# A change to a kernel

A Trainium2 kernel in raw Bass. Each change is traced through the code before it is run; then its result is given, and at the end why.

## The inputs

From the reference program:

~~~python
kernel_name = 'mk_flamingo_gated_d1_seqx_r8_c08aa6'
~~~

The reference program's inputs, by name, type and shape:

~~~text
x: float32 [128, 64, 128]
ctx_1024: float32 [128, 64, 128]
g_xattn: float32 [1]
g_ffn: float32 [1]
L0_ffn_router_w: float32 [8, 128]
L0_ffn_experts_bias: float32 [8]
L0_ffn_w1: float32 [8, 128, 256]
L0_ffn_w3: float32 [8, 128, 256]
L0_ffn_w2: float32 [8, 256, 128]
L0_ffn_sw1: float32 [1, 128, 256]
L0_ffn_sw3: float32 [1, 128, 256]
L0_ffn_sw2: float32 [1, 256, 128]
~~~

## The kernel

This version passes the check below. Parts that the changes do not touch are left out, as marked.

~~~python
import concourse.bass as bass
from concourse import mybir
from contextlib import ExitStack
def gated_attention_moe(nc, x, ctx_in, g_xattn, g_ffn, router_w, experts_bias, w1, w3, w2, sw1, sw3, sw2, out):
    fp32 = mybir.dt.float32
    bf16 = mybir.dt.bfloat16
    i32 = mybir.dt.int32
    ALU = mybir.AluOpType
    ACT = mybir.ActivationFunctionType
    X = mybir.AxisListType.X
    P = 128
    B, S, D = x.shape
    NH = 16
    HD = D // NH
    E, _, H = w1.shape
    HC = H // P
    K = 2
    T = 8
    CHUNK = T * P
    CHUNKS = B * S // CHUNK
    TOKEN_WORDS = CHUNK * D
    SCALE = float(HD) ** -0.5
    EPS = 1e-5
    NEG = -1e30
    ROUTED = K * T + E - 1
    HEAD = 3
    TAIL = ROUTED - HEAD
    BLOCKS = ROUTED + T
    FIRST = T + HEAD
    CAND = E * T
    SPARE = E - 1
    REGION = (CAND + SPARE) * P
    XR, YR = 6, 4
    XSLOTS = [len(range(j, ROUTED, XR)) for j in range(XR)]
    SLOTS = [len(range(j, ROUTED, YR)) for j in range(YR)]
    TURN, DOWN = 2, 3
    AHEAD = 2
    FETCH = 5
    LEAD = 12
    GATHERED = 7
    WIDTH = [(NH - g) * HD for g in range(NH)]
    START = [T * sum(WIDTH[:g]) for g in range(NH)]
    PAIRS = T * sum(WIDTH)
    POOL_DIAGS = [g for g in range(NH) if g in (1, 3, 5, 7, 9, 11, 13, 15)]
    DVE_DIAGS = [g for g in range(NH) if g not in POOL_DIAGS]
    def diagonal(g):
        return T * WIDTH[g] / 960 + .06
    FINISH = [("att", "dve", 1, 1.2), ("x1", "dve", 2, 1.3), ("ln2a", "dve", 3, 2.2), ("ln2b0", "act", 6, 0),
              ("ln2b1", "act", 7, 0), ("turn0", "pe", 7, .5), ("turned0", "act", 7, 0), ("turn1", "pe", 8, .5),
              ("turned1", "act", 8, 0), ("logit", "pe", 9, .3), ("top1", "dve", 10, 1.7), ("top2", "dve", 11, 1.7),
              ("rank", "pe", 12, .5), ("pos", "dve", 13, 1.9), ("seq", "pe", 14, .1), ("hit", "dve", 15, .5),
              ("table", "pe", 16, .1), ("tab", "dve", 17, .2)]
    ATTEND = [("ln1a", 2.2, 0, 0), ("ln1b0", 0, 0, 3), ("ln1b1", 0, 0, 4)]
    ATTEND += [(("qk", g), diagonal(g), 0, 5) for g in DVE_DIAGS]
    ATTEND += [(("score", g), diagonal(g), 0, 0) for g in DVE_DIAGS + POOL_DIAGS]
    ATTEND += [((name, half), 1.15, 0, 0) for name in ("max", "sub") for half in range(2)]
    ATTEND += [("exp", 0, 0, 0), (("sum", 0), 1.4, 0, 0), (("sum", 1), 1.4, 0, 0)]
    ATTEND += [(("pv", g), diagonal(g), .75 * diagonal(g), 0) for g in range(NH)]
    FINISH_DVE = [name for name, engine, _, _ in FINISH if engine == "dve"] + ["share"]
    FINISH_PE = [name for name, engine, _, _ in FINISH if engine == "pe"]
    ATTEND_UNITS = [name for name, _, _, _ in ATTEND if name not in ("ln1a", "ln1b0", "ln1b1", "exp")]
    COMBINE = [(("comb", t), 1.1) for t in range(0, T, 2)]
    def places(blocks, lead, finishes, attends, combines):
        blocks = [("", 0, 0)] * lead + blocks
        steps = len(blocks) + DOWN if blocks else 1
        at = {}
        spare_dve = [.35 * (lead <= k < len(blocks)) + .27 * (0 <= k - DOWN < len(blocks) and blocks[k - DOWN][0] == "s")
                     for k in range(steps)]
        spare_pe = [.86 * (lead <= k < len(blocks)) + .22 * (lead <= k - TURN < len(blocks)) + .43 * (lead <= k - DOWN < len(blocks)) +
                    .11 * is_routed(blocks, k + AHEAD) for k in range(steps)]
        for name, engine, turn, cost in FINISH if finishes else []:
            turn = min(turn, steps - 1)
            at[name] = turn
            if engine == "dve":
                spare_dve[turn] += cost
            elif engine == "pe":
                spare_pe[turn] += cost
        for n, (name, cost) in enumerate(COMBINE if combines else []):
            at[name] = min(TAIL + GATHERED + 2 * n, steps - 1)
            spare_dve[at[name]] += cost
        if attends:
            for pace in range(100, 10000, 5):
                k, place, dve, pe = 0, {}, 0.0, 0.0
                for name, cd, cp, first in ATTEND:
                    while k < min(first, steps - 1) or name not in ("ln1a", "ln1b0", "ln1b1") and max(dve + spare_dve[k] + cd / 2, pe + spare_pe[k] + cp / 2) > pace / 100:
                        dve = max(dve + spare_dve[k] - pace / 100, 0.0)
                        pe = max(pe + spare_pe[k] - pace / 100, 0.0)
                        k += 1
                        if k >= steps:
                            break
                    if k >= steps:
                        break
                    place[name] = k
                    dve += cd
                    pe += cp
                if len(place) == len(ATTEND):
                    break
            at.update(place)
        if finishes:
            at["dexp"] = at["exp"] if attends else at["pos"]
            at["share"] = max(at["dexp"] + 1, at["pos"]) if steps > 1 else 0
        return at
    def blocks_of(m, full=True):
        tail = [("r", 2, r) for r in range(HEAD, ROUTED)] if full else []
        head = ROUTED if m == CHUNKS else HEAD
        return tail + [("s", 1, t) for t in range(T)] + [("r", 1, r) for r in range(head)]
    def is_routed(blocks, k):
        return 0 <= k < len(blocks) and blocks[k][0] == "r"
    def copies(blocks, k):
        return 0 <= k - TURN < len(blocks) or is_routed(blocks, k + AHEAD)
    def copies_of(blocks):
        return sum(copies(blocks, k) for k in range(-AHEAD, len(blocks) + TURN))
    class Step:
        def __init__(self, i, h):
            self.i, self.h = i, h
            self.m = 2 * i + h
            m = self.m
            self.fixed = isinstance(m, int)
            early = self.fixed and m < 2
            self.attends = not self.fixed or m < CHUNKS
            self.blocks = [] if self.fixed and m in (0, CHUNKS + 1) else blocks_of(m if self.fixed else 2, not early)
            self.steps = len(self.blocks) + DOWN if self.blocks else 1
            self.combines = not early
            self.finishes = not self.fixed or 1 <= m <= CHUNKS
            self.lead = LEAD if self.fixed and m == 1 else 0
            self.at = places(self.blocks, self.lead, self.finishes, self.attends,
                             self.combines and not (self.fixed and m > CHUNKS))
            self.norm1 = 0 if self.fixed and m == 0 else 2 * m - 1
            self.norm2 = 2 * m if self.attends else 2 * m - 1
            self.buf1 = 0 if self.fixed and m == 0 else 1
            self.buf2 = 0 if self.attends else 1
            self.n0 = 0 if early else FIRST + (m - 2) * BLOCKS
            self.r0 = 0 if early else HEAD + (m - 2) * ROUTED
            self.s0 = 0 if early else (m - 1) * T
            self.c0 = 0 if early else copies_of(blocks_of(1, False)) + (m - 2) * copies_of(blocks_of(2))
        def units(self, k, names):
            return [u for u in names if self.at.get(u) == k]
        def chunk(self, back):
            return self.m - back
        def parity(self, back):
            return (self.h - back) % 2
        def order(self, back):
            return self.i + (self.h - back - self.parity(back)) // 2
        def copies_through(self, k):
            return self.c0 + sum(copies(self.blocks, j) for j in range(-AHEAD, k + 1))
        def routed_before(self, k):
            return self.r0 + sum(b[0] == "r" for b in self.blocks[:k])
        def shared_before(self, k):
            return self.s0 + sum(b[0] == "s" for b in self.blocks[:k])
    def need(eng, sem, count):
        if not isinstance(count, int) or count > 0:
            eng.wait_ge(sem, count)
# ... lines 153 to 155 left out
    rows_in = nc.dram_tensor("rows_in", [2 * REGION, D], fp32, kind="Internal").ap()
    rows_out = nc.dram_tensor("rows_out", [2 * REGION, D], fp32, kind="Internal").ap()
    def tokens(flat, at):
        return flat[bass.ds(at, TOKEN_WORDS)].rearrange("(p t d) -> p t d", p=P, t=T)
    stack = ExitStack()
    with stack:
        def sb(name, shape, dt=fp32):
            return stack.enter_context(nc.sbuf_tensor(name, shape, dt))
        def pb(name, shape):
            return stack.enter_context(nc.psum_tensor(name, shape, fp32))
        def sem(name):
            return stack.enter_context(nc.semaphore(name))
# ... lines 168 to 192 left out
        xt = sb("xt", [P, 2, T, D])
        ct = sb("ct", [P, 2, T, D])
# ... lines 195 to 201 left out
        xn1 = sb("xn1", [P, T, D])
        prod = sb("prod", [P, PAIRS])
        pv = sb("pv", [P, PAIRS])
# ... lines 205 to 210 left out
        x1 = sb("x1", [P, 2, T, D])
# ... lines 212 to 227 left out
        pos = sb("pos", [P, K * T], i32)
# ... lines 229 to 251 left out
        LOGIT = ps_l[:, 0:T * E].rearrange("p (t e) -> p t e", t=T)
        RANK = ps_l[:, T * E:2 * T * E].rearrange("p (t e) -> p t e", t=T)
        COUNT = ps_l[:, 2 * T * E:2 * T * E + E]
        SEQ = ps_l[:, 2 * T * E + E:2 * T * E + E + 1]
        TABLE = ps_l[0:1, 256:256 + 2 * ROUTED]
# ... lines 257 to 260 left out
        s_in = [s["in0"], s["in1"]]
# ... lines 262 to 264 left out
        s_ga = [sem(f"s_ga{t}") for t in range(T)]
        def diag(buf, g):
            return buf[:, START[g]:START[g] + T * WIDTH[g]]
        def tiled(ap, n):
            return ap.rearrange("p (t w) -> p t w", t=n)
        def paired(ap):
            return ap.rearrange("p (t q d) -> p t q d", t=T, d=HD)
        def by_head(ap):
            return ap.rearrange("p t (q d) -> p t q d", d=HD)
        block = stack.enter_context(nc.Block())
        @block.sync
        def _(sp):
            def load(at, h):
                sp.dma_start(xt[:, h], tokens(x_f, at)).then_inc(s_in[h], 16)
                sp.dma_start(ct[:, h], tokens(c_f, at)).then_inc(s_in[h], 16)
            load(0, 0)
            sp.dma_start(rw[:], router_w).then_inc(s["small"], 16)
            sp.dma_start(bias[:], experts_bias.partition_broadcast(P)).then_inc(s["small"], 16)
            load(TOKEN_WORDS, 1)
            sp.dma_start(w13[:, E, 0:H], sw1[0]).then_inc(s["w"], 16)
            sp.dma_start(w13[:, E, H:2 * H], sw3[0]).then_inc(s["w"], 16)
            sp.dma_start(w2s[:, E].rearrange("p (c d) -> p c d", c=HC), sw2[0].rearrange("(c p) d -> p c d", p=P))\
                .then_inc(s["w"], 16)
            sp.dma_start(w13[:, 0:E, 0:H], w1.rearrange("e d h -> d e h")).then_inc(s["w"], 16)
            sp.dma_start(w13[:, 0:E, H:2 * H], w3.rearrange("e d h -> d e h")).then_inc(s["w"], 16)
            for c in range(HC):
                sp.dma_start(w2s[:, 0:E, c * D:(c + 1) * D],
                             w2[:, c * P:(c + 1) * P, :].rearrange("e p d -> p e d")).then_inc(s["w"], 16)
            sp.wait_ge(s["ident0"], 4)
            sp.wait_ge(s_in[1], 32)
            sp.wait_ge(s["w"], 16 * (5 + HC))
            for buf in (rows_in, rows_out):
                sp.dma_start(buf.rearrange("(p n) d -> p n d", p=P),
                             empty[:].unsqueeze(1).broadcast_to([P, 2 * REGION // P, D])).then_inc(s["fill"], 16)
            def known(*counts):
                return [c if isinstance(c, int) else sp.to_reg(c) for c in counts]
            def step(st, more):
                blocks = st.blocks
                rows = {}
                def fetch(k):
                    kind, back, r = blocks[k]
                    if kind == "s":
                        return
                    par, chunk, j = st.parity(back), st.chunk(back), r % XR
                    made, scattered, turned = known(chunk + 1 if st.fixed else 1, 16 * K * T * (st.order(back) + 1),
                                                    ROUTED * chunk + (r - XR + 1 if r >= XR else 0) + 1)
                    if r == 0 and st.fixed:
                        sp.wait_ge(s["tab"], made)
                    row = sp.value_load(table[0:1, par, r:r + 1], min_val=0, max_val=CAND + SPARE - 1)
                    row = rows[k] = sp.snap(row * P + par * REGION)
                    sp.wait_ge(s_sc[par], scattered)
                    need(sp, s["xt"], turned)
                    sp.dma_start(xr[:, j], rows_in[bass.ds(row, P), :]).then_inc(s_xl[j], 16)
                def store(k):
                    kind, back, r = blocks[k]
                    if kind == "s":
                        return
                    par, chunk, j = st.parity(back), st.chunk(back), r % YR
                    row = rows.pop(k)
                    made, combined, made_next = known(ROUTED * chunk + r + 1, T * (chunk - 1) + 1, chunk + 2)
                    sp.wait_ge(s["yev"], made)
                    if r == 0:
                        need(sp, s["comb"], combined)
                    if r == ROUTED - 1 and not st.fixed:
                        sp.wait_ge(s["tab"], made_next)
                    sp.dma_start(rows_out[bass.ds(row, P), :], yr[:, j]).then_inc(s_ys[par][j], 16)
                for k in range(FETCH):
                    if k < len(blocks):
                        fetch(k)
                for k in range(st.steps):
                    if k + FETCH < len(blocks):
                        fetch(k + FETCH)
                    if 0 <= k - DOWN < len(blocks):
                        store(k - DOWN)
                    if k == 3 and more:
                        at = (st.m + 1) * TOKEN_WORDS
                        done, = known(st.m)
                        sp.wait_ge(s["x1"], done)
                        load(at, st.parity(1))
            step(Step(0, 1), True)
            with sp.Fori(1, CHUNKS // 2 - 1) as i:
                for h in range(2):
                    step(Step(i, h), True)
            step(Step(CHUNKS // 2 - 1, 0), True)
            step(Step(CHUNKS // 2 - 1, 1), False)
            step(Step(CHUNKS // 2, 0), False)
        @block.gpsimd
        def _(pool):
# ... lines 353 to 369 left out
            nc.gpsimd.iota(candf[:, 0:1], pattern=[[0, 1]], base=0, channel_multiplier=1,
                           allow_small_or_imprecise_dtypes=True).then_inc(s["cst"], 1)
            pool.wait_ge(s["ident0"], 4)
            nc.gpsimd.affine_select(out=ident[:], in_=ident[:], compare_op=ALU.not_equal, fill=1.0, base=0,
                                    pattern=[[-1, P]], channel_multiplier=1).then_inc(s["ident"], 1)
            nc.gpsimd.affine_select(out=below[:], in_=below[:], compare_op=ALU.is_ge, fill=0.0, base=-1,
                                    pattern=[[1, P]], channel_multiplier=-1).then_inc(s["ident"], 1)
            nc.gpsimd.affine_select(out=owner[:], in_=owner[:], compare_op=ALU.is_ge, fill=0.0, base=0,
                                    pattern=[[-T, E]], channel_multiplier=1).then_inc(s["ident"], 1)
            pool.wait_ge(s["ident"], 3)
            nc.gpsimd.affine_select(out=owner[:], in_=owner[:], compare_op=ALU.is_ge, fill=0.0, base=T - 1,
                                    pattern=[[T, E]], channel_multiplier=-1).then_inc(s["ident"], 1)
            pool.wait_ge(s["cst"], 11)
            def inv_std(n, buf):
                pool.wait_ge(s["mv"], T * (n + 1))
                need(pool, s["shift"], n)
                need(pool, s["xn"], T * (n - 1))
                nc.gpsimd.tensor_tensor(ve[:], mv[:, :, 1], eps[:], ALU.add).then_inc(s["ve"], 1)
                nc.gpsimd.tensor_tensor(nmean[:], mv[:, :, 0], minus[:], ALU.mult).then_inc(s["nm"], 1)
                pool.wait_ge(s["ve"], n + 1)
                nc.gpsimd.tensor_tensor(rstd[:, buf], ve[:], mhalf[:], ALU.pow).then_inc(s["rstd"], 1)
                pool.wait_ge(s["nm"], n + 1)
                pool.wait_ge(s["rstd"], n + 1)
                nc.gpsimd.tensor_tensor(shift[:, buf], nmean[:], rstd[:, buf], ALU.mult).then_inc(s["shift"], 1)
            def products(st):
                m = st.m
                pool.wait_ge(s["xn"], T * (st.norm1 + 1))
                need(pool, s["score"], NH * m)
                for g in POOL_DIAGS:
                    nc.gpsimd.tensor_tensor(tiled(diag(prod, g), T), xn1[:, :, g * HD:],
                                            ct[:, st.h, :, 0:WIDTH[g]], ALU.mult).then_inc(s["qkp"], 1)
            def scatter(st):
                par, c = st.parity(1), st.chunk(1)
                if st.fixed and c == 0:
                    pool.wait_ge(s["fill"], 32)
                pool.wait_ge(s["pos"], c + 1)
                pool.wait_ge(s["comb"], T * (c - 1) + 1) if not isinstance(c, int) or c > 0 else None
                pool.wait_ge(s["xt"], ROUTED * (c - 1) + 1) if not isinstance(c, int) or c > 0 else None
                nc.gpsimd.tensor_tensor(idx[:, par], pos[:], zeroi[:], ALU.add).then_inc(s["posi"], 1)
                pool.wait_ge(s["posi"], c + 1)
                nc.gpsimd.tensor_tensor(pause[:], zero[:, 0:1], zero[:, 1:2], ALU.add).then_inc(s["pause"], 1)
                for k in range(K):
                    for t in range(T):
                        pool.indirect_dma_start(
                            rows_in, bass.IndirectOffsetOnAxis(ap=idx[:, par, k * T + t:k * T + t + 1], axis=0),
                            xn2[:, t], None).then_inc(s_sc[par], 16)
            def gather(st):
                par, c = st.parity(2), st.chunk(2)
                pool.wait_ge(s["out"], 16 * (c + 1))
                for j in range(YR):
                    pool.wait_ge(s_ys[par][j], 16 * SLOTS[j] * (st.order(2) + 1))
                if st.fixed:
                    pool.wait_ge(s["pause2"], c)
                nc.gpsimd.tensor_tensor(pause2[:], zero[:, 0:1], zero[:, 1:2], ALU.add).then_inc(s["pause2"], 1)
                for t in range(T):
                    for k, dst in ((0, ya), (1, yb)):
                        pool.indirect_dma_start(
                            dst[:, t], None, rows_out,
                            bass.IndirectOffsetOnAxis(ap=idx[:, par, k * T + t:k * T + t + 1], axis=0))\
                            .then_inc(s_ga[t], 16)
            def step(st):
                if st.attends:
                    inv_std(st.norm1, st.buf1)
                if st.finishes:
                    inv_std(st.norm2, st.buf2)
                if st.attends:
                    products(st)
                if st.finishes:
                    scatter(st)
                if st.combines:
                    gather(st)
            step(Step(0, 0))
            step(Step(0, 1))
            with pool.Fori(1, CHUNKS // 2) as i:
                for h in range(2):
                    step(Step(i, h))
            step(Step(CHUNKS // 2, 0))
            step(Step(CHUNKS // 2, 1))
        @block.vector
        def _(dve):
            nc.vector.memset(sc[:], NEG).then_inc(s["route"], 1)
            nc.vector.memset(seq[:], 0.0).then_inc(s["comb"], 1)
            dve.wait_ge(s["cst"], 11)
# ... lines 453 to 473 left out
            dve.wait_ge(s["small"], 32)
            def norm_stats(src, n):
                for t in range(T):
                    nc.vector.bn_stats(stats[:, t, :], src[:, t, :]).then_inc(s["stats"], 1)
                dve.wait_ge(s["stats"], T * (n + 1))
                need(dve, s["shift"], n)
                nc.vector.memset(hold[:], 0.0).then_inc(s["hold"], 1)
                for t in range(T):
                    nc.vector.bn_aggr(mv[:, t, :], stats[:, t, :]).then_inc(s["mv"], 1)
            def over_e(ap):
                return ap.unsqueeze(2).broadcast_to([P, T, E])
            LINKS = 20
            def attend(st, unit):
                m, h = st.m, st.h
                ch = ct[:, h]
                name, g = unit if isinstance(unit, tuple) else (unit, None)
                part = slice(g * T // 2, (g + 1) * T // 2) if name in ("max", "sub", "sum") else None
                if name == "ln1a":
                    dve.wait_ge(s_in[h], 32 * (st.order(0) + 1))
                    need(dve, s["qkp"], len(POOL_DIAGS) * m)
                    norm_stats(xt[:, h], st.norm1)
                elif name == "qk":
                    if g == DVE_DIAGS[0]:
                        dve.wait_ge(s["xn"], T * (st.norm1 + 1))
                    nc.vector.tensor_tensor(tiled(diag(prod, g), T), xn1[:, :, g * HD:], ch[:, :, 0:WIDTH[g]],
                                            ALU.mult).then_inc(s["qkd"], 1)
                elif name == "score":
                    if g in DVE_DIAGS:
                        dve.wait_ge(s["qkd"], len(DVE_DIAGS) * m + DVE_DIAGS.index(g) + 1)
                    else:
                        dve.wait_ge(s["qkp"], len(POOL_DIAGS) * m + POOL_DIAGS.index(g) + 1)
                    nc.vector.tensor_reduce(sc[:, :, g:NH, g], paired(diag(prod, g)), X, ALU.add).then_inc(s["score"], 1)
                elif name == "max":
                    dve.wait_ge(s["score"], NH * (m + 1))
                    nc.vector.reduce_max(mx[:, part], sc[:, part], X).then_inc(s["mx"], 1)
                elif name == "sub":
                    dve.wait_ge(s["mx"], 2 * m + g + 1)
                    nc.vector.tensor_tensor(ex[:, part], sc[:, part], mx[:, part].unsqueeze(3).broadcast_to([P, T // 2, NH, NH]),
                                            ALU.subtract).then_inc(s["sub"], 1)
                elif name == "sum":
                    dve.wait_ge(s["exp"], 2 * m + g + 1)
                    nc.vector.reduce_sum(sm[:, part], ex[:, part], X).then_inc(s["sum"], 1)
                    dve.wait_ge(s["sum"], 2 * m + g + 1)
                    nc.vector.reciprocal(rs[:, part], sm[:, part]).then_inc(s["rs"], 1)
                elif name == "pv":
                    if g == 0:
                        need(dve, s["o"], m)
                        dve.wait_ge(s["exp"], 2 * m + 2)
                    nc.vector.tensor_tensor(paired(diag(pv, g)), by_head(ch)[:, :, 0:NH - g, :],
                                            ex[:, :, g:NH, g].unsqueeze(3).broadcast_to([P, T, NH - g, HD]),
                                            ALU.mult).then_inc(s["pv"], 1)
            def finish(st, unit):
                c, h = st.chunk(1), st.parity(1)
                base = R0 + LINKS * c
                def link(ins, n):
                    ins.then_inc(s["route"], 1)
                    dve.wait_ge(s["route"], base + n)
                def top(k, src):
                    link(nc.vector.reduce_max(m12[:, k], src[:], X), 2 + 6 * k)
                    link(nc.vector.tensor_tensor(eq[:], src[:], over_e(m12[:, k]), ALU.is_equal), 3 + 6 * k)
                    link(nc.vector.tensor_tensor(key[:], eq[:], rev[:].unsqueeze(1).broadcast_to([P, T, E]), ALU.mult), 4 + 6 * k)
                    link(nc.vector.reduce_max(kk[:, k], key[:], X), 5 + 6 * k)
                    link(nc.vector.tensor_tensor(oh[:, k], key[:], over_e(kk[:, k]), ALU.is_equal), 6 + 6 * k)
                if unit == "att":
                    dve.wait_ge(s["rs"], 2 * c + 2)
                    dve.wait_ge(s["o"], c + 1)
                    nc.vector.tensor_tensor(by_head(att[:]), by_head(ps_o[:]),
                                            rs[:].unsqueeze(3).broadcast_to([P, T, NH, HD]), ALU.mult).then_inc(s["att"], 1)
                elif unit == "x1":
                    dve.wait_ge(s["att"], c + 1)
                    nc.vector.scalar_tensor_tensor(x1[:, h], att[:], tg[:, 0:1], xt[:, h], ALU.mult, ALU.add)\
                        .then_inc(s["x1"], 1)
                elif unit == "ln2a":
                    dve.wait_ge(s["x1"], c + 1)
                    nc.vector.memset(hold[:], 0.0).then_inc(s["hold"], 1)
                    norm_stats(x1[:, h], st.norm2)
# ... lines 550 to 558 left out
                elif unit == "pos":
# ... lines 560 to 564 left out
                    link(nc.vector.reduce_sum(posr[:], posm[:].rearrange("p k t e -> p (k t) e"), X), 16)
                    nc.vector.tensor_copy(pos[:], posr[:]).then_inc(s["pos"], 1)
                    link(nc.vector.tensor_tensor(cnt[:], COUNT, owner[:], ALU.mult), 17)
                    link(nc.vector.reduce_sum(cnt1[:], cnt[:], X), 18)
# ... lines 569 to 577 left out
                elif unit == "share":
                    dve.wait_ge(s["dexp"], c + 1)
                    nc.vector.tensor_scalar(dd[:, 2], dd[:, 1], 1.0, None, ALU.add).then_inc(s["cw"], 1)
                    dve.wait_ge(s["cw"], 4 * c + 1)
# ... lines 582 to 586 left out
            def expert(st, k):
                blocks = st.blocks
                if 0 <= k < len(blocks):
                    n = st.n0 + k
                    dve.wait_ge(s["sil"], n + 1)
                    need(dve, s["et"], n - 2 if k >= 3 else st.n0)
                    nc.vector.tensor_tensor(eo[:, k % 3], sil[:, k % 2], ps_g[k % 2][:, H:], ALU.mult).then_inc(s["eo"], 1)
                j = k - DOWN
                if 0 <= j < len(blocks) and blocks[j][0] == "s":
                    t = blocks[j][2]
                    par = st.parity(1)
                    dve.wait_ge(s["y"], st.n0 + j + 1)
                    nc.vector.scalar_tensor_tensor(xo[:, par, t], ps_y[j % 2][:, 0:D], tg[:, 1:2], x1[:, par, t],
                                                   ALU.mult, ALU.add).then_inc(s["sh"], 1)
            def combine(st, t0):
                par, c = st.parity(2), st.chunk(2)
                dve.wait_ge(s["cw"], 4 * (c + 1))
                for t in (t0, t0 + 1):
                    dve.wait_ge(s_ga[t], 32 * (c + 1))
                    nc.vector.scalar_tensor_tensor(ya[:, t], ya[:, t], cw[:, par, 0, t:t + 1], xo[:, par, t],
                                                   ALU.mult, ALU.add).then_inc(s["part"], 1)
                for t in (t0, t0 + 1):
                    dve.wait_ge(s["part"], T * c + t + 1)
                    nc.vector.scalar_tensor_tensor(ya[:, t], yb[:, t], cw[:, par, 1, t:t + 1], ya[:, t],
                                                   ALU.mult, ALU.add).then_inc(s["comb"], 1)
            def step(st):
                for k in range(st.lead + st.steps):
                    expert(st, k - st.lead)
                    for unit in st.units(k, ["ln1a"]):
                        attend(st, unit)
                    for unit in st.units(k, FINISH_DVE):
                        finish(st, unit)
                    for unit in st.units(k, ATTEND_UNITS):
                        attend(st, unit)
                    for unit, _ in COMBINE:
                        if st.at.get(unit) == k:
                            combine(st, unit[1])
                if st.combines and not st.attends and st.m == CHUNKS + 1:
                    for t in range(0, T, 2):
                        combine(st, t)
            step(Step(0, 0))
            step(Step(0, 1))
            with dve.Fori(1, CHUNKS // 2) as i:
                for h in range(2):
                    step(Step(i, h))
            step(Step(CHUNKS // 2, 0))
            step(Step(CHUNKS // 2, 1))
        @block.scalar
        def _(act):
            act.dma_start(gate[:, 0:1], g_xattn.partition_broadcast(P)).then_inc(s["gates"], 16)
            act.dma_start(gate[:, 1:2], g_ffn.partition_broadcast(P)).then_inc(s["out"], 16)
            act.wait_ge(s["gates"], 16)
# ... lines 639 to 641 left out
            nc.scalar.copy(rwT[:], ps_e[:, 0:E]).then_inc(s["rwtc"], 1)
            def normalise(src, dst, n, buf, half):
                act.wait_ge(s["shift"], n + 1)
                for t in range(half * T // 2, (half + 1) * T // 2):
                    nc.scalar.activation(dst[:, t], src[:, t], ACT.Identity, bias=shift[:, buf, t:t + 1],
                                         scale=rstd[:, buf, t:t + 1]).then_inc(s["xn"], 1)
            def attend(st, unit):
                m = st.m
                if unit in ("ln1b0", "ln1b1"):
                    need(act, s["qkp"], len(POOL_DIAGS) * m)
                    need(act, s["qkd"], len(DVE_DIAGS) * m)
                    normalise(xt[:, st.h], xn1, st.norm1, st.buf1, unit == "ln1b1")
                elif unit == "exp":
                    for half in range(2):
                        act.wait_ge(s["sub"], 2 * m + half + 1)
                        part = slice(half * T // 2, (half + 1) * T // 2)
                        nc.scalar.activation(ex[:, part], ex[:, part], ACT.Exp, scale=SCALE).then_inc(s["exp"], 1)
            def finish(st, unit):
                c, back = st.chunk(1), 1
                if unit in ("ln2b0", "ln2b1"):
                    if not st.fixed or c > 0:
                        act.wait_ge(s_sc[st.parity(back + 1)], 16 * K * T * (st.order(back + 1) + 1))
                        act.wait_ge(s["xnt"], T * c)
                    normalise(x1[:, st.parity(back)], xn2, st.norm2, st.buf2, unit == "ln2b1")
                elif unit in ("turned0", "turned1"):
                    half = int(unit == "turned1")
                    need(act, s["gu"], st.n0)
                    act.wait_ge(s["xnt"], T * c + T // 2 * (half + 1))
                    nc.scalar.copy(xnT[:, half * T // 2:(half + 1) * T // 2], ps_x[:]).then_inc(s["xntc"], 1)
                elif unit == "dexp":
                    act.wait_ge(s["d"], c + 1)
                    nc.scalar.activation(dd[:, 1], dd[:, 0], ACT.Exp).then_inc(s["dexp"], 1)
            def result(st):
                c = st.chunk(2)
                at = c * TOKEN_WORDS
                at = at if st.fixed else act.snap(at)
                act.wait_ge(s["comb"], T * (c + 1) + 1)
                act.dma_start(tokens(o_f, at), ya[:]).then_inc(s["out"], 16)
            def expert(st, k):
                blocks = st.blocks
                if 0 <= k < len(blocks):
                    n = st.n0 + k
                    act.wait_ge(s["gu"], n + 1)
                    need(act, s["eo"], n - 1 if k >= 2 else st.n0)
                    nc.scalar.activation(sil[:, k % 2], ps_g[k % 2][:, 0:H], ACT.Silu).then_inc(s["sil"], 1)
                if copies(blocks, k):
                    first, last = HC * P, HC * P
                    if 0 <= k - TURN < len(blocks):
                        act.wait_ge(s["et"], st.n0 + k - TURN + 1)
                        first = 0
                    if is_routed(blocks, k + AHEAD):
                        act.wait_ge(s["xt"], st.routed_before(k + AHEAD) + 2)
                        last += P
                    need(act, s["gu"], st.n0 + min(max(k, 0), len(blocks)))
                    need(act, s["y"], st.n0 + max(k - DOWN - 1, 0))
                    nc.scalar.copy(turned[:, k % 3, first:last], ps_e[:, first:last]).then_inc(s["turned"], 1)
                j = k - DOWN
                if 0 <= j < len(blocks) and blocks[j][0] == "r":
                    _, back, r = blocks[j]
                    par = st.parity(back)
                    act.wait_ge(s["y"], st.n0 + j + 1)
                    if r >= YR:
                        act.wait_ge(s_ys[par][r % YR], 16 * (SLOTS[r % YR] * st.order(back) + r // YR))
                    else:
                        need(act, s_ys[1 - par][r % YR], 16 * SLOTS[r % YR] * (st.order(back + 1) + 1))
                    nc.scalar.copy(yr[:, r % YR], ps_y[j % 2][:, 0:D]).then_inc(s["yev"], 1)
            def step(st):
                for k in range(-AHEAD if st.blocks else 0, st.lead + st.steps):
                    expert(st, k - st.lead)
                    for unit in st.units(k, ["ln1b0", "ln1b1"]):
                        attend(st, unit)
                    for unit in st.units(k, ["ln2b0", "ln2b1", "turned0", "turned1"]):
                        finish(st, unit)
                    for unit in st.units(k, ["exp"]):
                        attend(st, unit)
                    for unit in st.units(k, ["dexp"]):
                        finish(st, unit)
                if st.combines:
                    result(st)
            step(Step(0, 0))
            step(Step(0, 1))
            with act.Fori(1, CHUNKS // 2) as i:
                for h in range(2):
                    step(Step(i, h))
            step(Step(CHUNKS // 2, 0))
            step(Step(CHUNKS // 2, 1))
            act.wait_ge(s["out"], 16 * (CHUNKS + 1))
        @block.tensor
        def _(pe):
            pe.wait_ge(s["ident"], 4)
            pe.wait_ge(s["cst"], 11)
            pe.wait_ge(s["small"], 32)
            nc.tensor.transpose(ps_e[:, 0:E], rw[:], ident[0:E, 0:E]).then_inc(s["rwt"], 1)
            pe.wait_ge(s["rwtc"], 1)
            nc.tensor.transpose(ps_e[:, 0:P], ident[:], ident[:]).then_inc(s["xt"], 1)
            def attend(st, g):
                m = st.m
                if g == 0:
                    need(pe, s["att"], m)
                pe.wait_ge(s["pv"], NH * m + g + 1)
                half = T // 2
                for n in range(2):
                    last = nc.tensor.matmul(ps_o[:, n * half:(n + 1) * half, g * HD:], ident[:],
                                            tiled(diag(pv, g), T)[:, n * half:(n + 1) * half, :],
                                            start=(g == 0), stop=(g == NH - 1))
                if g == NH - 1:
                    last.then_inc(s["o"], 1)
            def finish(st, unit):
                c = st.chunk(1)
                if unit in ("turn0", "turn1"):
                    half = int(unit == "turn1")
                    pe.wait_ge(s["xn"], T * st.norm2 + T // 2 * (half + 1))
                    need(pe, s["xntc"], 2 * c + half)
                    need(pe, s["tab"], c)
                    for t in range(half * T // 2, (half + 1) * T // 2):
                        nc.tensor.transpose(ps_x[:, t % (T // 2)], xn2[:, t, :], ident[:]).then_inc(s["xnt"], 1)
                elif unit == "logit":
                    pe.wait_ge(s["xntc"], 2 * c + 2)
                    for t in range(T):
                        last = nc.tensor.matmul(LOGIT[:, t], xnT[:, t], rwT[:], start=True, stop=True)
                    last.then_inc(s["logit"], 1)
                elif unit == "rank":
                    pe.wait_ge(s["mask"], c + 1)
                    nc.tensor.matmul(RANK, below[:], mask[:], start=True, stop=False)
                    for d in range(1, T):
                        nc.tensor.matmul(RANK[:, d:], ones[:], mask[:, 0:T - d], start=False, stop=(d == T - 1))
                    for t in range(T):
                        last = nc.tensor.matmul(COUNT, ones[:], mask[:, t], start=(t == 0), stop=(t == T - 1))
                    last.then_inc(s["rank"], 1)
                elif unit == "seq":
                    pe.wait_ge(s["used"], c + 1)
                    nc.tensor.matmul(SEQ, below[:], used[:], start=True, stop=True).then_inc(s["seqp"], 1)
                elif unit == "table":
                    pe.wait_ge(s["hit"], c + 1)
                    for n in range(2):
                        last = nc.tensor.matmul(TABLE[:, n * ROUTED:(n + 1) * ROUTED], cand[:, n:n + 1], hit[:],
                                                start=True, stop=True)
                    last.then_inc(s["tabp"], 1)
            def step(st):
                blocks = st.blocks
                which = {}
                def turn_rows(k):
                    _, back, r = blocks[k]
                    q = st.routed_before(k)
                    j = r % XR
                    pe.wait_ge(s_xl[j], 16 * (XSLOTS[j] * st.chunk(back) + r // XR + 1))
                    nc.tensor.transpose(ps_e[:, HC * P:], xr[:, j], ident[:]).then_inc(s["xt"], 1)
                def look_up(k):
                    _, back, r = blocks[k]
                    which[k] = pe.value_load(table[0:1, st.parity(back), ROUTED + r:ROUTED + r + 1], min_val=0, max_val=E)
                def weights(buf, k):
                    return buf[:, E] if blocks[k][0] == "s" else buf[:, bass.ds(which[k], 1)]
                def up(k):
                    n = st.n0 + k
                    if blocks[k][0] == "s":
                        rows = xnT[:, blocks[k][2]]
                        pe.wait_ge(s["xntc"], 2 * st.m)
                    else:
                        rows = turned[:, (k - AHEAD) % 3, HC * P:]
                        pe.wait_ge(s["turned"], st.copies_through(k - AHEAD))
                    need(pe, s["eo"], n - 1 if k >= 2 else st.n0)
                    if k + 1 < len(blocks) and blocks[k + 1][0] == "r" and blocks[k + 1][2] == 0:
                        pe.wait_ge(s["tab"], st.chunk(blocks[k + 1][1]) + 1)
                    nc.tensor.matmul(ps_g[k % 2][:], rows, weights(w13, k), start=True, stop=True).then_inc(s["gu"], 1)
                def turn(k):
                    n = st.n0 + k
                    pe.wait_ge(s["eo"], n + 1)
                    for c in range(HC):
                        last = nc.tensor.transpose(ps_e[:, c * P:(c + 1) * P], eo[:, k % 3, c * P:(c + 1) * P], ident[:])
                    last.then_inc(s["et"], 1)
# ... lines 812 to 828 left out
                for turn_no in range(-AHEAD if blocks else 0, st.lead + st.steps):
# ... lines 830 to 845 left out
                            attend(st, unit[1])
                    for unit in st.units(turn_no, FINISH_PE):
                        finish(st, unit)
            step(Step(0, 0))
            pe.wait_ge(s["w"], 16 * (5 + HC))
            step(Step(0, 1))
            with pe.Fori(1, CHUNKS // 2) as i:
                for h in range(2):
                    step(Step(i, h))
            step(Step(CHUNKS // 2, 0))
_INS = ["x", "ctx_1024", "g_xattn", "g_ffn", "L0_ffn_router_w", "L0_ffn_experts_bias", "L0_ffn_w1", "L0_ffn_w3",
        "L0_ffn_w2", "L0_ffn_sw1", "L0_ffn_sw3", "L0_ffn_sw2"]
def kernel(**inputs):
    import numpy as _np
    import concourse.bacc as _bacc
    from concourse import mybir as _mybir
# ... lines 862 to 864 left out
    for name in _INS:
        a = _np.ascontiguousarray(inputs[name])
        arrays[f"in_{name}"] = a
        args.append(nc.dram_tensor(f"in_{name}", a.shape, _mybir.dt.from_np(a.dtype), kind="ExternalInput").ap())
    shape = inputs["x"].shape
    args.append(nc.dram_tensor("out_0", shape, _mybir.dt.float32, kind="ExternalOutput").ap())
# ... lines 871 to 874 left out
~~~

## The check

Each version is built for the chip and then run in the instruction-level simulator with its race detector on. The run must end, and the outputs must be finite and agree with the reference within bounds. A version can fail by a data race, a semaphore race, a deadlock, NaN or inf, wrong values, a read of memory that it has not written, or a refusal by the build. The simulator fills memory that was never written with NaN and refuses most reads of bytes that still belong to an earlier tile.

## Change 1, to the kernel above

~~~diff
--- before.py
+++ after.py
@@ -43,6 +43,8 @@
     PAIRS = T * sum(WIDTH)
     POOL_DIAGS = [g for g in range(NH) if g in (1, 3, 5, 7, 9, 11, 13, 15)]
     DVE_DIAGS = [g for g in range(NH) if g not in POOL_DIAGS]
+    PV_COST = 1.2
+    QK_AFTER = 2
     def diagonal(g):
         return T * WIDTH[g] / 960 + .06
     FINISH = [("att", "dve", 1, 1.2), ("x1", "dve", 2, 1.3), ("ln2a", "dve", 3, 2.2), ("ln2b0", "act", 6, 0),
@@ -50,17 +52,20 @@
               ("turned1", "act", 8, 0), ("logit", "pe", 9, .3), ("top1", "dve", 10, 1.7), ("top2", "dve", 11, 1.7),
               ("rank", "pe", 12, .5), ("pos", "dve", 13, 1.9), ("seq", "pe", 14, .1), ("hit", "dve", 15, .5),
               ("table", "pe", 16, .1), ("tab", "dve", 17, .2)]
-    ATTEND = [("ln1a", 2.2, 0, 0), ("ln1b0", 0, 0, 3), ("ln1b1", 0, 0, 4)]
-    ATTEND += [(("qk", g), diagonal(g), 0, 5) for g in DVE_DIAGS]
-    ATTEND += [(("score", g), diagonal(g), 0, 0) for g in DVE_DIAGS + POOL_DIAGS]
-    ATTEND += [((name, half), 1.15, 0, 0) for name in ("max", "sub") for half in range(2)]
-    ATTEND += [("exp", 0, 0, 0), (("sum", 0), 1.4, 0, 0), (("sum", 1), 1.4, 0, 0)]
-    ATTEND += [(("pv", g), diagonal(g), .75 * diagonal(g), 0) for g in range(NH)]
+    ATTEND = [(("score", g), diagonal(g), 0) for g in DVE_DIAGS + POOL_DIAGS]
+    ATTEND += [((name, half), 1.15, 0) for name in ("max", "sub") for half in range(2)]
+    ATTEND += [("exp", 0, 0), ("ln1a", 2.2, 0), (("sum", 0), 1.4, 0), (("sum", 1), 1.4, 0)]
+    for g in range(NH):
+        ATTEND += [(("pv", g), diagonal(g), PV_COST * diagonal(g))]
+        if QK_AFTER <= g < QK_AFTER + len(DVE_DIAGS):
+            early = DVE_DIAGS[g - QK_AFTER]
+            ATTEND += [(("qk", early), diagonal(early), 0)]
+    NEXT = ["ln1a"] + [("qk", g) for g in DVE_DIAGS]
     FINISH_DVE = [name for name, engine, _, _ in FINISH if engine == "dve"] + ["share"]
     FINISH_PE = [name for name, engine, _, _ in FINISH if engine == "pe"]
-    ATTEND_UNITS = [name for name, _, _, _ in ATTEND if name not in ("ln1a", "ln1b0", "ln1b1", "exp")]
+    ATTEND_UNITS = [name for name, _, _ in ATTEND if name != "exp"]
     COMBINE = [(("comb", t), 1.1) for t in range(0, T, 2)]
-    def places(blocks, lead, finishes, attends, combines):
+    def places(blocks, lead, finishes, attends, nexts, combines):
         blocks = [("", 0, 0)] * lead + blocks
         steps = len(blocks) + DOWN if blocks else 1
         at = {}
@@ -81,8 +86,10 @@
         if attends:
             for pace in range(100, 10000, 5):
                 k, place, dve, pe = 0, {}, 0.0, 0.0
-                for name, cd, cp, first in ATTEND:
-                    while k < min(first, steps - 1) or name not in ("ln1a", "ln1b0", "ln1b1") and max(dve + spare_dve[k] + cd / 2, pe + spare_pe[k] + cp / 2) > pace / 100:
+                units = [u for u in ATTEND if nexts or u[0] not in NEXT]
+                for name, cd, cp in units:
+                    first = place["ln1a"] + 4 if name[0] == "qk" else at["ln2b1"] if name == "ln1a" and finishes else 0
+                    while k < min(first, steps - 1) or max(dve + spare_dve[k] + cd / 2, pe + spare_pe[k] + cp / 2) > pace / 100:
                         dve = max(dve + spare_dve[k] - pace / 100, 0.0)
                         pe = max(pe + spare_pe[k] - pace / 100, 0.0)
                         k += 1
@@ -93,11 +100,14 @@
                     place[name] = k
                     dve += cd
                     pe += cp
-                if len(place) == len(ATTEND):
+                if len(place) == len(units):
                     break
             at.update(place)
+            if nexts:
+                at["ln1b0"] = min(at["ln1a"] + 2, steps - 1)
+                at["ln1b1"] = min(at["ln1a"] + 3, steps - 1)
         if finishes:
-            at["dexp"] = at["exp"] if attends else at["pos"]
+            at["dexp"] = max(at["exp"], at["top2"]) if attends else at["pos"]
             at["share"] = max(at["dexp"] + 1, at["pos"]) if steps > 1 else 0
         return at
     def blocks_of(m, full=True):
@@ -118,16 +128,17 @@
             self.fixed = isinstance(m, int)
             early = self.fixed and m < 2
             self.attends = not self.fixed or m < CHUNKS
-            self.blocks = [] if self.fixed and m in (0, CHUNKS + 1) else blocks_of(m if self.fixed else 2, not early)
+            self.blocks = [] if self.fixed and m in (-1, 0, CHUNKS + 1) else blocks_of(m if self.fixed else 2, not early)
             self.steps = len(self.blocks) + DOWN if self.blocks else 1
             self.combines = not early
             self.finishes = not self.fixed or 1 <= m <= CHUNKS
+            self.nexts = not self.fixed or m < CHUNKS - 1
             self.lead = LEAD if self.fixed and m == 1 else 0
-            self.at = places(self.blocks, self.lead, self.finishes, self.attends,
+            self.at = places(self.blocks, self.lead, self.finishes, self.attends, self.nexts,
                              self.combines and not (self.fixed and m > CHUNKS))
-            self.norm1 = 0 if self.fixed and m == 0 else 2 * m - 1
+            self.norm1 = 0 if self.fixed and m < 0 else 2 * m + 1
+            self.buf1 = 0 if self.fixed and m < 0 else 1
             self.norm2 = 2 * m if self.attends else 2 * m - 1
-            self.buf1 = 0 if self.fixed and m == 0 else 1
             self.buf2 = 0 if self.attends else 1
             self.n0 = 0 if early else FIRST + (m - 2) * BLOCKS
             self.r0 = 0 if early else HEAD + (m - 2) * ROUTED
@@ -391,11 +402,12 @@
                 pool.wait_ge(s["nm"], n + 1)
                 pool.wait_ge(s["rstd"], n + 1)
                 nc.gpsimd.tensor_tensor(shift[:, buf], nmean[:], rstd[:, buf], ALU.mult).then_inc(s["shift"], 1)
-            def products(st):
+            def products(st, diags):
                 m = st.m
-                pool.wait_ge(s["xn"], T * (st.norm1 + 1))
-                need(pool, s["score"], NH * m)
-                for g in POOL_DIAGS:
+                if diags[0] == POOL_DIAGS[0]:
+                    pool.wait_ge(s["xn"], T * (2 * m if not st.fixed or m > 0 else 1))
+                    need(pool, s["score"], NH * m)
+                for g in diags:
                     nc.gpsimd.tensor_tensor(tiled(diag(prod, g), T), xn1[:, :, g * HD:],
                                             ct[:, st.h, :, 0:WIDTH[g]], ALU.mult).then_inc(s["qkp"], 1)
             def scatter(st):
@@ -429,20 +441,25 @@
                             .then_inc(s_ga[t], 16)
             def step(st):
                 if st.attends:
-                    inv_std(st.norm1, st.buf1)
+                    products(st, POOL_DIAGS[:2])
                 if st.finishes:
                     inv_std(st.norm2, st.buf2)
                 if st.attends:
-                    products(st)
+                    products(st, POOL_DIAGS[2:])
+                if st.nexts:
+                    inv_std(st.norm1, st.buf1)
                 if st.finishes:
                     scatter(st)
                 if st.combines:
                     gather(st)
+            inv_std(0, 0)
             step(Step(0, 0))
             step(Step(0, 1))
-            with pool.Fori(1, CHUNKS // 2) as i:
+            with pool.Fori(1, CHUNKS // 2 - 1) as i:
                 for h in range(2):
                     step(Step(i, h))
+            step(Step(CHUNKS // 2 - 1, 0))
+            step(Step(CHUNKS // 2 - 1, 1))
             step(Step(CHUNKS // 2, 0))
             step(Step(CHUNKS // 2, 1))
         @block.vector
@@ -486,16 +503,16 @@
             def attend(st, unit):
                 m, h = st.m, st.h
                 ch = ct[:, h]
+                nh = st.parity(-1)
                 name, g = unit if isinstance(unit, tuple) else (unit, None)
                 part = slice(g * T // 2, (g + 1) * T // 2) if name in ("max", "sub", "sum") else None
                 if name == "ln1a":
-                    dve.wait_ge(s_in[h], 32 * (st.order(0) + 1))
-                    need(dve, s["qkp"], len(POOL_DIAGS) * m)
-                    norm_stats(xt[:, h], st.norm1)
+                    dve.wait_ge(s_in[nh], 32 * (st.order(-1) + 1))
+                    norm_stats(xt[:, nh], st.norm1)
                 elif name == "qk":
                     if g == DVE_DIAGS[0]:
                         dve.wait_ge(s["xn"], T * (st.norm1 + 1))
-                    nc.vector.tensor_tensor(tiled(diag(prod, g), T), xn1[:, :, g * HD:], ch[:, :, 0:WIDTH[g]],
+                    nc.vector.tensor_tensor(tiled(diag(prod, g), T), xn1[:, :, g * HD:], ct[:, nh, :, 0:WIDTH[g]],
                                             ALU.mult).then_inc(s["qkd"], 1)
                 elif name == "score":
                     if g in DVE_DIAGS:
@@ -612,8 +629,6 @@
             def step(st):
                 for k in range(st.lead + st.steps):
                     expert(st, k - st.lead)
-                    for unit in st.units(k, ["ln1a"]):
-                        attend(st, unit)
                     for unit in st.units(k, FINISH_DVE):
                         finish(st, unit)
                     for unit in st.units(k, ATTEND_UNITS):
@@ -624,11 +639,15 @@
                 if st.combines and not st.attends and st.m == CHUNKS + 1:
                     for t in range(0, T, 2):
                         combine(st, t)
+            for unit in NEXT:
+                attend(Step(-1, 1), unit)
             step(Step(0, 0))
             step(Step(0, 1))
-            with dve.Fori(1, CHUNKS // 2) as i:
+            with dve.Fori(1, CHUNKS // 2 - 1) as i:
                 for h in range(2):
                     step(Step(i, h))
+            step(Step(CHUNKS // 2 - 1, 0))
+            step(Step(CHUNKS // 2 - 1, 1))
             step(Step(CHUNKS // 2, 0))
             step(Step(CHUNKS // 2, 1))
         @block.scalar
@@ -648,9 +667,9 @@
             def attend(st, unit):
                 m = st.m
                 if unit in ("ln1b0", "ln1b1"):
-                    need(act, s["qkp"], len(POOL_DIAGS) * m)
-                    need(act, s["qkd"], len(DVE_DIAGS) * m)
-                    normalise(xt[:, st.h], xn1, st.norm1, st.buf1, unit == "ln1b1")
+                    need(act, s["qkp"], len(POOL_DIAGS) * (m + 1))
+                    need(act, s["qkd"], len(DVE_DIAGS) * (m + 1))
+                    normalise(xt[:, st.parity(-1)], xn1, st.norm1, st.buf1, unit == "ln1b1")
                 elif unit == "exp":
                     for half in range(2):
                         act.wait_ge(s["sub"], 2 * m + half + 1)
@@ -708,21 +727,25 @@
             def step(st):
                 for k in range(-AHEAD if st.blocks else 0, st.lead + st.steps):
                     expert(st, k - st.lead)
-                    for unit in st.units(k, ["ln1b0", "ln1b1"]):
-                        attend(st, unit)
                     for unit in st.units(k, ["ln2b0", "ln2b1", "turned0", "turned1"]):
                         finish(st, unit)
                     for unit in st.units(k, ["exp"]):
                         attend(st, unit)
                     for unit in st.units(k, ["dexp"]):
                         finish(st, unit)
+                    for unit in st.units(k, ["ln1b0", "ln1b1"]):
+                        attend(st, unit)
                 if st.combines:
                     result(st)
+            for unit in ("ln1b0", "ln1b1"):
+                attend(Step(-1, 1), unit)
             step(Step(0, 0))
             step(Step(0, 1))
-            with act.Fori(1, CHUNKS // 2) as i:
+            with act.Fori(1, CHUNKS // 2 - 1) as i:
                 for h in range(2):
                     step(Step(i, h))
+            step(Step(CHUNKS // 2 - 1, 0))
+            step(Step(CHUNKS // 2 - 1, 1))
             step(Step(CHUNKS // 2, 0))
             step(Step(CHUNKS // 2, 1))
             act.wait_ge(s["out"], 16 * (CHUNKS + 1))
@@ -849,9 +872,11 @@
             step(Step(0, 0))
             pe.wait_ge(s["w"], 16 * (5 + HC))
             step(Step(0, 1))
-            with pe.Fori(1, CHUNKS // 2) as i:
+            with pe.Fori(1, CHUNKS // 2 - 1) as i:
                 for h in range(2):
                     step(Step(i, h))
+            step(Step(CHUNKS // 2 - 1, 0))
+            step(Step(CHUNKS // 2 - 1, 1))
             step(Step(CHUNKS // 2, 0))
 _INS = ["x", "ctx_1024", "g_xattn", "g_ffn", "L0_ffn_router_w", "L0_ffn_experts_bias", "L0_ffn_w1", "L0_ffn_w3",
         "L0_ffn_w2", "L0_ffn_sw1", "L0_ffn_sw3", "L0_ffn_sw2"]
~~~

### Trace

1. The hunks, in diff order.
- Constants: `PV_COST`, `QK_AFTER`. `ATTEND` becomes triples and starts with the scores; `ln1a` follows `exp`, and `qk` units are mixed among the `pv` units. `NEXT` is new.
- `places`: a `nexts` argument, a new lower bound `first`, `ln1b0/1` set from `ln1a`, and `dexp` at `max(exp, top2)`.
- `Step`: m = -1 allowed, `nexts`, and `norm1 = 2m+1` with `buf1 = 1`.
- Pool: `products` split in two, `inv_std(norm1)` moved behind the products, one `inv_std(0, 0)` up front, last loop trip (two steps) peeled.
- DVE: `ln1a` and `qk` work on chunk m+1 through `nh`. The `qkp` wait leaves `ln1a`; the prelude runs `NEXT`.
- Act: `ln1b` counts use m+1, it runs last in a turn, and a prelude is added.
- Act and PE loops are peeled like SP's. Buffers touched: `xt`, `ct`, `xn1`, `prod`, `stats`, `mv`, `shift`, `rstd`. Semaphores touched include `s_in`, `xn`, `qkd`, `qkp`, `shift`.

2. Does `Step(-1, 1)` build? m = -1 gives blocks [], steps 1, finishes False, nexts True. `first` for `ln1a` is 0 because `finishes` is False. With D = 128 and HD = 8 (D as the 128-wide transposes imply), `PAIRS` is 8704 and total DVE cost about 35, PE about 12, so some pace below 100 fits everything into turn 0. `ln1b0 = min(2, 0) = 0`. `norm1` is 0 and `buf1` 0. `parity(-1)` is 0 and `order(-1)` is -1 + (1+1-0)//2 = 0, so `s_in[0] >= 32` is chunk 0's load. It builds.

3. Normalisation numbering. Prelude n = 0 (chunk 0). Step 0 has n = 1 (chunk 1). Step m has `norm2 = 2m` (chunk m-1), then `norm1 = 2m+1` (chunk m+1). Step C-1 has only 2C-2; step C has 2C-1 in buffer 1. No number is skipped and buffers alternate. DVE runs `ln2a` (turn 3) before `ln1a`, held to `at["ln2b1"]` = 7 or later. Pool calls the same order. Act has `ln2b` at 6 and 7 and `ln1b` at `ln1a`+2, +3. All three engines agree.

4. Are `mv` and `shift` protected now that `ln1a` lost `need(dve, s["qkp"], ...)`? `norm_stats` still has `need(dve, s["shift"], n)` before `bn_aggr`; shift n-1 comes after `ve`, `nm` and `rstd`. `shift[:, buf]` is rewritten under `need(pool, s["xn"], T * (n - 1))`, which covers user n-2. The lost wait guarded neither buffer.

5. Is `xn1` overwritten while products still read it? In step m Act writes chunk m+1 after `qkp >= 8(m+1)` and `qkd >= 8(m+1)`: every product of chunks 0..m. Pool reads chunk m after `xn >= T*2m`, which includes n = 2m-1, exactly chunk m's; for m = 0 it waits T. DVE waits T(2m+2) for chunk m+1. These waits close it.

6. Is `prod` overwritten before its scores? DVE `qk` for m+1 is listed after `pv` 2; `max` earlier waited `score >= NH*(m+1)` on the same engine. Pool in step m+1 waits the same count. Closed.

7. `ct` and `xt`. Load m+1 is issued in SP step m at k = 3 after `x1 >= m`. `x1` of chunk m-1 sits at DVE turn 2, behind `att` and `o`, so `pv` of m-1 has finished with `ct[nh]`. DVE reads the new half at turn 7 or later after `s_in[nh] >= 32(order(-1)+1)`: m = 0 gives 32 on half 1; m = 1 gives order 1, 64 on half 0. Act and Pool inherit the order through `shift` and `xn`. The next overwrite needs `x1 >= m+2`. No race here.

8. Deadlock question one: scores may now start at turn 0, yet Pool has `inv_std(norm2)` between `POOL_DIAGS[:2]` and the rest, waiting on `mv` from `ln2a` at DVE turn 3. Score 5 must not be placed before turn 3. Before it stand DVE-diagonal scores (5.28), score 1 (1.06) and score 3 (.93): 7.27, plus half of its own .79. In a full step turns 0 to 2 carry 3.55 of other cost, so placement by turn 2 needs pace about 3.74. In step 1, with lead, those turns carry 2.5 and it needs about 3.39.

9. The paces. A full step (taking E = 8, 34 turns) has DVE cost about 63 in all, and PE base near 1.62 a turn plus 12 for `pv` spread over roughly the last 20 turns: pace about 2.2. Step 1 has 26 turns, DVE about 52, and PE about 28 in its last 12 turns: about 2.4. Both stay well under the thresholds. Within turn 3 `FINISH_DVE` precedes `ATTEND_UNITS`, so score 5 at turn 3 is also safe. In step 0 no `inv_std(norm2)` exists. The cycle does not form with these numbers.

10. Deadlock question two: `inv_std(norm1)` now precedes `scatter` and `gather`. DVE `comb` at turn 27 waits `s_ga`, and SP fetches the head rows around k = 23. `ln1a` must precede these. At pace 2.2, scores and max/sub (14.6) plus finishes (10.7) and expert cost place it near turn 13. `scatter` needed `pos` at turn 13 anyway. Margin is about ten turns.

11. `qk` waits `xn` from Act at `ln1a`+3, while `qk` is held to `ln1a`+4. Act's `ln1b` needs `qkp` from Pool, whose products need, of this step's work, only `ln2a`. In step 0 all is turn 0: Act runs `exp`, then `ln1b`; DVE runs `ln1a`, sums, `pv`, and `qk` among them. Pool finishes its products and then `inv_std(1)`. Nothing circles.

12. `dexp` waits `s["d"]`. Its increment is in the left-out part of `finish`. The placement at `top2` or later matches it if `top2` makes the difference; no printed line contradicts that.

13. `rs`: `att` reads chunk m-1 at turn 1, and `sum` comes only after `exp`. `ex`: `att` waited `o >= m`, hence every `pv` of m-1, before `sub`. `ps_o`: PE keeps `need(pe, s["att"], m)`. `pv` keeps `need(dve, s["o"], m)`.

14. Last steps: `nexts` is false at m = C-1, so `units` drops `NEXT` and `place["ln1a"]` is never looked up; Pool skips `inv_std(norm1)`. Peeled fixed steps add `pause2 >= c` waits, with c gathers already issued. PE's partly hidden step passes `unit[1]` to `attend`; "ln1a" in the list does not look like a match, though the test itself is not printed.

15. Weighing. No fault was found. The riskiest place is score 5 against `inv_std(norm2)`, closed by the turn costs and by `FINISH_DVE` running before `ATTEND_UNITS`. The riskiest new access is the early write of `xn1`, closed by `need(act, s["qkp"], len(POOL_DIAGS) * (m + 1))`. Residual doubt lies in the estimated placements and the hidden `d` increment, either of which would show as a hang. The forecast is a pass.

Verdict before the run: it passes the check (chance of passing: 80 in 100).

### Result

The version deadlocked.

~~~text
DeadlockException: Deadlock detected!
simulate(): machine quiescent with 53 timeline(s) still parked — deadlock:
  core 0 I-3214: parked on SemWait { wait: SyncWait { sync_type: semaphore, id: 113, ant_name: Some("s_mv"), wait_mode: sem_ge_imm, wait_value: Some(32), wait_reg: None }, receive_overhead_ns: 8 }
  core 0 I-4280: parked on SemWait { wait: SyncWait { sync_type: semaphore, id: 110, ant_name: Some("s_in0"), wait_mode: sem_ge_imm, wait_value: Some(64), wait_reg: None }, receive_overhead_ns: 7 }
  core 0 I-6454: parked on SemWait { wait: SyncWait { sync_type: semaphore, id: 117, ant_name: Some("s_shift"), wait_mode: sem_ge_imm, wait_value: Some(4), wait_reg: None }, receive_overhead_ns: 8 }
[cut]
~~~

## Trying a fix

`s_mv` at 32 is Pool's `inv_std(3)`. `s_in0` at 64 is DVE's `ln1a` in step m = 1, normalisation 3, waiting for chunk 2. `s_shift` at 4 is Act's `ln1b0` for the same number. The rest of the message is cut. In SP's step 1 the blocks are eight shared ones, then three routed ones. At k = 3, `fetch(k + FETCH)` is `fetch(8)`, the first routed block with r = 0, and it waits `tab >= 1`. The load of chunk 2 stands behind it. DVE makes `tab` at turn 17, while the change places `ln1a` for m + 1 earlier in that same step. DVE waits for the load, and the load waits for DVE. The load must be issued before `fetch(8)`. Turn k = 2 is enough, because fetches 0 to 7 wait for nothing in step 1. Later steps reach an r = 0 fetch only long after the load.

~~~diff
--- before.py
+++ after.py
@@ -348,5 +348,5 @@
                     if 0 <= k - DOWN < len(blocks):
                         store(k - DOWN)
-                    if k == 3 and more:
+                    if k == 2 and more:
                         at = (st.m + 1) * TOKEN_WORDS
                         done, = known(st.m)
~~~

In step 1 the load now waits only for `x1 >= 1`, which DVE reaches at turn 2, before `ln1a` at turn 7 or later. That `x1` wait still covers every reader of the overwritten halves of `xt` and `ct`. In later steps `fetch(8)` and `store(0)` now stand behind `x1`, which needs neither, since eight blocks are already fetched. The remaining risk is a second fault hidden by the first, in estimated placements or left-out lines. Chance of passing: 85 in 100.

The patched version passed the check.

The run confirms that issuing the load one turn sooner ends the deadlock; no run was made on a chip. The patch cures the fault. In later steps `fetch(8)` and `store(0)` now stand behind `x1`, so that overlap is given up. Placing the `k == 3` load above `if k + FETCH < len(blocks):` would give the same order of instructions on SP, so it would serve as well and give up the same overlap. The cause names `tab` alone, on an unprinted turn for `ln1a`, but `sp.wait_ge(s_sc[par], scattered)` gates `fetch(8)` as well. SP's own parked wait is not in the printed part of the message, and the line that increments `tab` is left out, so SP's place in the cycle is read from the code.

## Why change 1 failed

Each engine runs its waits in program order, as the code shows, so every wait ahead of a load gates it too. Here `s_sc` closes the cycle even if `ln1a` came after `tab`, because Pool now runs `inv_std(st.norm1, st.buf1)` before `scatter`. Before the change `ln1a` in step 1 read chunk 1, loaded up front. A chip would hang too (not run): the Trainium skill's hang page lists unsatisfiable semaphore waits.

The trace in hindsight. Step 7 went wrong. It says "Load m+1 is issued in SP step m at k = 3 after `x1 >= m`" and treats that wait as the only gate, asking only about races. It did not read what precedes the load in the same turn, `fetch(k + FETCH)`.

Step 10 saw that `inv_std(norm1)` now precedes `scatter`, but placed SP's head fetch "around k = 23", which holds for a full step only, with E = 8 assumed. In step 1 it is k = 3, and LEAD delays the expert blocks on DVE, Act and PE but not SP's loop, so the turn numbers do not compare. No margin in turns could help there. Step 11 followed the new order through step 0 only, and its "Nothing circles" is false for step 1. The values in step 7 (64 on half 0) and step 3 (`norm1 = 2m+1`) were right. The patched version keeps them and changes only when the load is issued.

To carry over. When a consumer is moved a step earlier, into the step that issues the load that feeds it, list every wait ahead of that load on the issuing queue, in the short first steps as well as the full ones, and follow each to see whether it needs the consumer.
